# A change to a kernel

A Trainium2 kernel in Tile for eight cores. Each change is traced through the code before it is run; then its result is given, and at the end why.

## The inputs

From the reference program:

~~~python
kernel_name = 'mk_adj_preln_d2_adj_r2_7ee320'
~~~

The reference program's inputs, by name, type and shape, before any split over the cores:

~~~text
x: bfloat16 [8192, 128]
adj: bfloat16 [8192, 8192]
L0_gnn_W: bfloat16 [128, 128]
L0_gnn_b: bfloat16 [128]
L1_gnn_gcn_w: bfloat16 [128, 128]
L1_gnn_gcn_b: bfloat16 [128]
L1_gnn_ln_g: bfloat16 [128]
L1_gnn_ln_b: bfloat16 [128]
L1_gnn_w_in: bfloat16 [128, 512]
L1_gnn_conv_w: bfloat16 [256, 4]
L1_gnn_conv_b: bfloat16 [256]
L1_gnn_w_xp: bfloat16 [256, 40]
L1_gnn_w_dt: bfloat16 [8, 256]
L1_gnn_b_dt: bfloat16 [256]
L1_gnn_A_log: bfloat16 [256, 16]
L1_gnn_D_skip: bfloat16 [256]
L1_gnn_w_out: bfloat16 [256, 128]
~~~

## The kernel

This version passes the check below. Parts that the changes do not touch are left out, as marked.

~~~python
from collections import deque
import numpy as np
import concourse.bass as bass
import concourse.tile as tile
from concourse import mybir
from concourse.masks import make_identity
BF = mybir.dt.bfloat16
F32 = mybir.dt.float32
AF = mybir.ActivationFunctionType
ALU = mybir.AluOpType
PSUM = bass.MemoryType.PSUM
def input_shard_spec():
    return {}
def kernel(tc, ins, outs):
    nc = tc.nc
    V, S, G, T = nc.vector, nc.scalar, nc.gpsimd, nc.tensor
    x, adj, out = ins["x"], ins["adj"], outs[0]
    W0, b0 = ins["L0_gnn_W"], ins["L0_gnn_b"]
    gcn_w, gcn_b = ins["L1_gnn_gcn_w"], ins["L1_gnn_gcn_b"]
    ln_g, ln_b = ins["L1_gnn_ln_g"], ins["L1_gnn_ln_b"]
    w_in, conv_w, conv_b = ins["L1_gnn_w_in"], ins["L1_gnn_conv_w"], ins["L1_gnn_conv_b"]
    w_xp, w_dt, b_dt = ins["L1_gnn_w_xp"], ins["L1_gnn_w_dt"], ins["L1_gnn_b_dt"]
# ... lines 23 to 27 left out
    NW = len(waves)
    wof = {b: (w, j) for w, bl in enumerate(waves) for j, b in enumerate(bl)}
    NB = [len(bl) for bl in waves]
    rv = [nc.dram_tensor(f"rv{b}", [4, 16, 8, 128], BF, kind="Internal") for b in range(8)]
    bcr = [nc.dram_tensor(f"bcr{b}", [32, 8, 128], BF, kind="Internal") for b in range(8)]
    oall = [nc.dram_tensor(f"oall{b}", [8, 128, 128], BF, kind="Internal") for b in range(8)]
    mask_c = nc.inline_tensor(np.array([[0.0]] + [[1.0]] * 7, np.float32))
    per = tc.alloc_tile_pool(name="per", bufs=1)
    big = tc.alloc_tile_pool(name="big", bufs=1)
    BB = 64 * 128 * 2
    adjT = [big.tile([128, 64, NB[w] * 128], BF, name=f"adjT{w}", offset=waves[w][0] * BB) for w in range(NW)]
    haloT = per.tile([128, 64, 24], BF, name="haloT")
    h2all = per.tile([128, 8, 1024], BF, name="h2all")
    x1 = per.tile([128, 8, 128], F32, name="x1")
    ident = per.tile([128, 128], BF, name="ident")
    identf = per.tile([128, 128], F32, name="identf")
    yr = [per.tile([128, 2, 128], BF, name=f"yr{b}") for b in range(8)]
    drecv = [y[0:8, :, :].rearrange("p h t -> p (h t)").bitcast(F32) for y in yr]
    epsc = per.tile([128, 2], F32, name="epsc")
    WT = per.tile([128, 128], BF, name="WT")
    gw = per.tile([128, 128], BF, name="gw")
    b0bc = per.tile([128, 128], BF, name="b0bc")
    Wk = per.tile([128, 4, 256], BF, name="Wk")
    wz = per.tile([128, 256], BF, name="wz")
    wbc = per.tile([128, 2, 32], BF, name="wbc")
    wo = per.tile([128, 2, 128], BF, name="wo")
    vec = per.tile([128, 15], F32, name="vec")
    vb = per.tile([128, 9], BF, name="vb")
    Asc = per.tile([128, 4], F32, name="Asc")
    mask = per.tile([128, 1], F32, name="mask")
    selY = per.tile([128, 32], BF, name="selY")
    Cm = per.tile([128, 128], BF, name="Cm")
    J1 = per.tile([128, 128], BF, name="J1")
    dinv_own = per.tile([128, 8], F32, name="dinv_own")
    dinv = per.tile([128, 8, 8], F32, name="dinv")
    rr = per.tile([128, 8], F32, name="rr")
    h3h = per.tile([128, 24], BF, name="h3h")
    W2 = per.tile([128, 2, 256], BF, name="W2")
    mb = per.tile([128, 1], F32, name="mb")
    SO = 7 * BB
    wnat = big.tile([128, 128], BF, name="wnat", offset=SO)
    wxc = big.tile([128, 256], BF, name="wxc", offset=SO + 256)
    cwb = big.tile([128, 1024], BF, name="cwb", offset=SO + 768)
    wxp = big.tile([128, 2, 40], BF, name="wxp", offset=SO + 3072)
    wdt = big.tile([8, 256], BF, name="wdt", offset=SO + 3328)
    wxT = big.tile([8, 2, 128], BF, name="wxT", offset=SO + 3840)
    av = big.tile([128, 4], BF, name="av", offset=SO + 2816)
    ae = big.tile([128, 4], F32, name="ae", offset=SO + 2848)
    gb, gv, bv = vec[:, 0:1], vec[:, 1:2], vec[:, 2:3]
    cb, ncb, zb, nzb, bdt, Dk = vec[:, 3:5], vec[:, 5:7], vec[:, 7:9], vec[:, 9:11], vec[:, 11:13], vec[:, 13:15]
    hp = tc.alloc_tile_pool(name="hp", bufs=1)
    hall = hp.tile([128, 8, 1024], BF, name="hall")
    xo = hp.tile([128, 8, 128], BF, name="xo")
    h0 = hp.tile([128, 8, 128], BF, name="h0")
    shared = [hall[:], h2all[:]] + [y[:] for y in yr]
    shared += [t[:, :, :, :] for t in rv] + [t[:, :, :] for t in bcr] + [t[:, :, :] for t in oall]
    with tc.collective(replica_groups=[list(range(8))], shared_outs=shared, sems=16 + 4 * 8) as cc, tc.manual_schedule():
        sems = list(cc.sems)
        make_identity(nc, ident[:])
        make_identity(nc, identf[:])
# ... lines 88 to 90 left out
        G.tensor_tensor(Cm[:], ident[:], J1[:], op=ALU.subtract)
        idv = ident[:].rearrange("p (g d) -> p g d", g=4)
        G.tensor_add(selY[:], idv[:, 0, :], idv[:, 1, :])
        G.tensor_add(selY[:], selY[:], idv[:, 2, :])
        G.tensor_add(selY[:], selY[:], idv[:, 3, :])
        with tc.tile_pool(name="warm", bufs=1, space=PSUM) as wps:
            wt_ = wps.tile([128, 128], BF, name="wt_")
            for _ in range(40):
                T.transpose(wt_[:], ident[:], ident[:])
        def rstd(dst, src, eps):
            S.activation(dst, src, AF.Ln, bias=epsc[:, 0:1] if eps == 1e-5 else epsc[:, 1:2])
            S.activation(dst, dst, AF.Exp, scale=-0.5)
        lp = tc.alloc_tile_pool(name="ln0", bufs=1)
        xv = x[:, :].rearrange("(b c p) m -> c p b m", c=8, p=128)
        st0 = lp.tile([128, 8, 6], F32, name="st0")
        mv0 = lp.tile([128, 8, 2], F32, name="mv0")
# ... lines 107 to 117 left out
        def send_h0(p):
            sl = slice(p * 256, p * 256 + 256)
            sm_ = sems[0] if p == 0 else sems[12 + p]
            inc = cc.remote_dma_broadcast_einops(hall[:, :, sl], h0[:, 2 * p:2 * p + 2, :].rearrange("p b f -> p (b f)"),
                                                 remote_sem=sm_, repeat="R p c -> S p R c")
            cc.wait_inc(sm_, inc, acquire=[hall[:, :, sl]])
        Av = A_log[:, :].rearrange("(h s p) (g i) -> s h g p i", h=2, s=8, g=4)
        small = deque([
# ... lines 126 to 144 left out
        def load_small():
            if small:
                o, i = small.popleft()
                nc.sync.dma_start(out=o, in_=i)
        def setup_t(ps):
            T.transpose(ps[:, 0:64].bitcast(BF), wnat[:], ident[:])
            for h in range(2):
                T.transpose(ps[0:8, 64 + h * 64:128 + h * 64].bitcast(BF), wxp[:, h, 0:8], ident[:])
            V.tensor_copy(WT[:], ps[:, 0:64].bitcast(BF))
            V.tensor_copy(wxT[:].rearrange("p h c -> p (h c)"), ps[0:8, 64:192].bitcast(BF))
        def setup_wk(k):
            cwv = cwb[:].rearrange("p (c k) -> p k c", k=4)
            G.tensor_tensor(Wk[:, k, :], wxc[:], cwv[:, k, :], op=ALU.mult)
        def setup_wbc():
            for h in range(2):
                for w in range(2):
                    G.tensor_copy(wbc[:, h, :].rearrange("p (g w i) -> p w g i", g=4, w=2)[:, w, :, :],
                                  wxp[:, h, 8 + 16 * w:24 + 16 * w].rearrange("p (g i) -> p g i", g=4))
        def setup_w2(ps):
            for h in range(2):
                T.matmul(ps[:, h * 256:h * 256 + 256], lhsT=wxT[:, h, :], rhs=wdt[:], start=True, stop=True)
            V.tensor_copy(W2[:].rearrange("p h c -> p (h c)"), ps[:])
        def setup_vec():
            V.tensor_copy(vec[:, 0:3], vb[:, 0:3])
            V.tensor_copy(bdt, vb[:, 7:9])
            S.activation(ae[:], av[:], AF.Exp)
            V.tensor_scalar(Asc[:], ae[:], -1.0, 0.0, op0=ALU.mult, op1=ALU.add)
            V.tensor_scalar(mb[:], mask[:], -1.0, bv, op0=ALU.add, op1=ALU.mult)
        def setup_bias(ps):
            lb = vb[:, 2:3]
            for h in range(2):
# ... lines 176 to 185 left out
        acc0 = tc.alloc_tile_pool(name="acc0", bufs=1, space=PSUM)
        a0A = acc0.tile([128, 4, 128], F32, name="a0A")
        a0B = acc0.tile([128, 2, 128], F32, name="a0B")
        a0C = acc0.tile([128, 2, 128], F32, name="a0C")
        a0 = [a0A[:, 0:2, :], a0A[:, 2:4, :], a0B[:], a0C[:]]
        npool = tc.alloc_tile_pool(name="nat", bufs=5)
        sm = tc.alloc_tile_pool(name="sm", bufs=2)
        tps = tc.alloc_tile_pool(name="tp", bufs=2, space=PSUM)
        dps = tc.alloc_tile_pool(name="dps", bufs=1, space=PSUM)
        def hblk(c, b):
            return hall[:, c, b * 128:(b + 1) * 128]
        def arhs(q, b):
            w, j = wof[b]
            return adjT[w][:, q, j * 128:(j + 1) * 128]
        started = set()
        def mm0(s, p):
            bank = (0, 0, 0, 0, 1, 1, 2, 2)[p]
            first = bank not in started
            started.add(bank)
            for c in range(8):
                T.matmul(a0[p // 2][:, p % 2, :], lhsT=hblk(c, s), rhs=arhs(s * 8 + c, p), start=first and c == 0,
                         stop=(s == 7 and c == 7), skip_group_check=True)
        pend = deque()
        def drain(n):
            while pend and n > 0:
                mm0(*pend.popleft())
                n -= 1
        dsums = {}
        def load(b, kc):
            nt = npool.tile([128, 2048], BF, name="nt")
            cs = slice(kc * 2048, kc * 2048 + 2048)
            nc.sync.dma_start(out=nt[:], in_=adv[bass.ds(pid, 1), b, :, cs].rearrange("a p m -> (a p) m"))
            return nt
        hnat = big.tile([24, 8192], BF, name="hnat", offset=6 * BB)
        def load_halo():
            nc.sync.dma_start(out=hnat[0:3, :], in_=adh[bass.ds((pid + 63) % 64, 1), 125:128, :].rearrange("a p m -> (a p) m"))
            nc.sync.dma_start(out=hnat[3:24, :], in_=adh[bass.ds(pid + 7, 7, step=8), 125:128, :])
        jkA = h2all[:, 0:2, :].rearrange("p c f -> p (c f)")
        jkD = h2all[:, 2:4, :].rearrange("p c f -> p (c f)")
        def degree(b, kc, nt):
            if kc == 0:
                dsums[b] = sm.tile([128, 5], F32, name="dp")
# ... lines 228 to 238 left out
        def transp(b, kc, nt):
            pt = tps.tile([128, 16, 128], BF, name="pt")
            pts[b, kc] = pt
            rows = 128 if b < 8 else 24
            for c in range(16):
                o = c * 128 + (kc * 2048 if b == 8 else 0)
                T.transpose(pt[:, c, 0:rows], nt[0:rows, o:o + 128], ident[0:rows, 0:rows])
        def evac(b, kc):
            pt = pts.pop((b, kc))
            qs = slice(kc * 16, kc * 16 + 16)
            if b < 8:
                w, j = wof[b]
                V.tensor_copy(adjT[w][:, qs, j * 128:(j + 1) * 128], pt[:])
            else:
                V.tensor_copy(haloT[:, qs, :], pt[:, :, 0:24])
        def sum_d(b):
            dsum = sm.tile([128, 1], F32, name="dsum")
# ... lines 256 to 258 left out
            rss[b] = sm.tile([128, 1], F32, name="rs")
# ... lines 260 to 262 left out
        rss = {}
        def prescale(lo, hi):
            sb = sqd[:, lo:hi].unsqueeze(2).to_broadcast([128, hi - lo, 128])
            G.tensor_tensor(x1[:, lo:hi, :], xo[:, lo:hi, :], sb, op=ALU.mult)
            G.tensor_tensor(Bb[:, lo:hi, :], b0bc[:].unsqueeze(1).to_broadcast([128, hi - lo, 128]), sb, op=ALU.mult)
        sqd = lp.tile([128, 8], F32, name="sqd")
        epd = lp.tile([128, 8], F32, name="epd")
        Bb = lp.tile([128, 8, 128], BF, name="Bb")
        drt = {}
        def send_pe(b):
            drt[b] = dps.tile([128, 512], F32, name="dr")
            T.matmul(drt[b][0:1, 0:128], lhsT=rss[b][:], rhs=identf[:], start=True, stop=True)
        def send_d(b):
            dsend = sm.tile([1, 128], F32, name="dsend")
            V.tensor_copy(dsend[:], drt.pop(b)[0:1, 0:128])
            inc = cc.remote_dma_broadcast_einops(drecv[b], dsend[:], remote_sem=sems[1 + b],
                                                 repeat="R p c -> S (R p) c")
            cc.wait_inc(sems[1 + b], inc, acquire=[drecv[b]])
        def recv_pe(b):
            drt[b] = dps.tile([128, 512], F32, name="dr")
            T.transpose(drt[b][:, 128:136], drecv[b], identf[0:8, 0:8])
        def recv_d(b):
            V.tensor_copy(dinv[:, b, :], drt.pop(b)[:, 128:136])
            if b == 7:
                for c in range(8):
                    V.tensor_scalar(hblk(c, b), hblk(c, b), dinv[:, b, c:c + 1], 0.0, op0=ALU.mult, op1=ALU.add)
            else:
                hb = hall[:, :, b * 128:(b + 1) * 128]
                G.tensor_tensor(hb, hb, dinv[:, b, :].unsqueeze(2).to_broadcast([128, 8, 128]), op=ALU.mult)
        known, loaded = [], []
        def know(b):
            known.append(b)
            for p in loaded:
                pend.append((b, p))
        def have(b):
            loaded.append(b)
            for k in known:
                pend.append((k, b))
# ... lines 301 to 303 left out
        def load_upto(n):
            nonlocal nload
            while nload < min(n, 32):
                nts[order[nload]] = load(*order[nload])
                nload += 1
# ... lines 309 to 314 left out
        for t, (b, kc) in enumerate(order):
# ... lines 316 to 351 left out
            if t == 11:
                setup_t(dps.tile([128, 512], F32, name="dr"))
# ... lines 354 to 357 left out
            if t == 15:
                setup_w2(dps.tile([128, 512], F32, name="dr"))
            if t == 23:
                setup_bias(dps.tile([128, 512], F32, name="dr"))
# ... lines 362 to 365 left out
        def by_p():
            rest = sorted(pend, key=lambda sp: sp[1])
            pend.clear()
            pend.extend(rest)
# ... lines 370 to 384 left out
        st = lp.tile([128, 8, 6], F32, name="st1")
        mv = lp.tile([128, 8, 2], F32, name="mv1")
        h2 = h0
        s0 = lp.tile([128, 8, 128], BF, name="s0")
        def epi(p):
            bs = (2 * p, 2 * p + 1)
            po = tps.tile([128, 2, 128], F32, name="po", tag="pt")
# ... lines 392 to 409 left out
            inc = cc.remote_dma_broadcast_einops(h2all[:, :, sl], h2[:, pr, :].rearrange("p b f -> p (b f)"),
                                                 remote_sem=sems[9 + p], repeat="R p c -> S p R c")
            cc.wait_inc(sems[9 + p], inc, acquire=[h2all[:, :, sl]])
        drain(len([1 for sp in pend if sp[1] < 4]))
        for b in range(4):
# ... lines 415 to 435 left out
        fr = tc.alloc_tile_pool(name="fr", bufs=1, reuse_waits="tile")
        keep = tc.alloc_tile_pool(name="keep", bufs=1, reuse_waits="tile")
        sc = tc.alloc_tile_pool(name="sc", bufs=2, reuse_waits="tile")
        ps = tc.alloc_tile_pool(name="ps1", bufs=1, space=PSUM, reuse_waits="tile")
        uD, sz = {}, {}
        l1q, a1s = deque(), {}
        def l1_start(w):
            n = NB[w] * 128
            a1s[w] = ps.tile([128, 256], F32, name="a1")
            def one(q):
                b, c = q // 8, q % 8
                T.matmul(a1s[w][:, 0:n], lhsT=h2all[:, c, b * 128:(b + 1) * 128], rhs=adjT[w][:, q, :],
                         start=(q == 0), stop=(q == 63))
            for q in range(64):
                l1q.append((one, q))
        def l1fill(k):
            while k > 0 and l1q:
                f, q = l1q.popleft()
                f(q)
                k -= 1
        def front(w):
            bl, nb_ = waves[w], NB[w]
            n = nb_ * 128
            m = n + 24 if w == 0 else n
            fills = ([5, 6, 24, 24, 64] if w == 0 else [4, 4, 14, 14, 28]) if w < 2 else [0] * 5
            if w == 0:
                l1_start(0)
                a1h = ps.tile([128, 256], F32, name="a1h", tag="HX")
                for q in range(64):
                    b, c = q // 8, q % 8
                    l1fill(1)
                    T.matmul(a1h[:, 0:24], lhsT=h2all[:, c, b * 128:(b + 1) * 128], rhs=haloT[:, q, :],
                             start=(q == 0), stop=(q == 63))
            l1fill(100)
            a1 = a1s[w]
            s1 = fr.tile([128, 256], BF, name="s1")
            S.activation(s1[:, 0:n], a1[:, 0:n], AF.Copy)
            if w == 0:
                S.activation(s1[:, n:m], a1h[:, 0:24], AF.Copy)
            if w + 1 < NW:
                l1_start(w + 1)
            hps = ps.tile([128, 256], F32, name="hps", tag="HX")
            T.matmul(hps[:, 0:m], lhsT=gw[:], rhs=s1[:, 0:m], start=True, stop=True)
            l1fill(fills[0])
            hr = fr.tile([128, 256], BF, name="hr")
            S.activation(hr[:, 0:m], hps[:, 0:m], AF.Relu, bias=gb)
            yield
            cv = ps.tile([128, 2, 256], F32, name="cv", tag="HC")
            cen, var = cv[:, 0, :], cv[:, 1, :]
            T.matmul(cen[:, 0:m], lhsT=Cm[:], rhs=hr[:, 0:m], start=True, stop=True, skip_group_check=True)
            l1fill(fills[1])
            sq = fr.tile([128, 256], BF, name="sq")
            S.activation(sq[:, 0:m], cen[:, 0:m], AF.Square)
            yield
            T.matmul(var[:, 0:m], lhsT=J1[:], rhs=sq[:, 0:m], start=True, stop=True, skip_group_check=True)
            l1fill(fills[2])
            rs = fr.tile([128, 256], F32, name="rs")
            rstd(rs[:, 0:m], var[:, 0:m], 1e-5)
            yield
            h3 = fr.tile([128, 2, 131], BF, name="h3")
            if w == 0:
                V.scalar_tensor_tensor(h3h[:], cen[:, n:m], gv, rs[:, n:m], op0=ALU.mult, op1=ALU.mult)
            V.scalar_tensor_tensor(h3[:, 0:nb_, 3:131], cen[:, 0:n].rearrange("p (j t) -> p j t", t=128), gv,
                                   rs[:, 0:n].rearrange("p (j t) -> p j t", t=128), op0=ALU.mult, op1=ALU.mult)
            if w == 0:
                V.tensor_scalar(h3h[:, 0:3], h3h[:, 0:3], mask[:, 0:1], mb[:, 0:1], op0=ALU.mult, op1=ALU.add)
            V.tensor_copy(h3[:, 0:nb_, 0:3], h3h[:, bl[0] * 3:bl[0] * 3 + nb_ * 3].rearrange("p (j r) -> p j r", r=3))
            xc = ps.tile([128, 2, 2, 128], F32, name="xc")
            zp = ps.tile([128, 2, 2, 128], F32, name="zp")
            for h in range(2):
                for j in range(nb_):
                    for tap in range(4):
                        T.matmul(xc[:, h, j, :], lhsT=Wk[:, tap, h * 128:(h + 1) * 128], rhs=h3[:, j, tap:tap + 128],
                                 start=(tap == 0), stop=(tap == 3))
            for h in range(2):
                T.matmul(zp[:, h, 0:nb_, :], lhsT=wz[:, h * 128:(h + 1) * 128], rhs=h3[:, 0:nb_, 3:131], start=True, stop=True)
            l1fill(fills[3])
            yield
            e1 = fr.tile([128, 2, 2, 128], F32, name="e1")
            e1v = e1[:, :, 0:nb_, :]
            for h in range(2):
                S.activation(e1[:, h, 0:nb_, :], xc[:, h, 0:nb_, :], AF.Exp, scale=-1.0, bias=ncb[:, h:h + 1])
            S.activation(e1v, e1v, AF.Ln, bias=1.0)
            S.activation(e1v, e1v, AF.Exp, scale=-1.0)
            yield
            u = fr.tile([128, 2, 2, 128], BF, name="u")
            for h in range(2):
                V.scalar_tensor_tensor(u[:, h, 0:nb_, :], xc[:, h, 0:nb_, :], cb[:, h:h + 1], e1[:, h, 0:nb_, :],
                                       op0=ALU.add, op1=ALU.mult)
            dbc = ps.tile([32, 256], F32, name="dbc", tag="HX")
            for h in range(2):
                T.matmul(dbc[:, 0:n], lhsT=wbc[:, h, :], rhs=u[:, h, 0:nb_, :], start=(h == 0), stop=(h == 1))
            dtp = ps.tile([128, 2, 256], F32, name="dtp", tag="D")
            for j in range(2):
                for h in range(2):
                    T.matmul(dtp[:, j, 0:n], lhsT=W2[:, h, j * 128:(j + 1) * 128], rhs=u[:, h, 0:nb_, :], start=(h == 0), stop=(h == 1))
            l1fill(fills[4])
            yield
            bcs = fr.tile([32, 2, 128], BF, name="bcs")
            S.activation(bcs[:, 0:nb_, :], dbc[:, 0:n].rearrange("p (j t) -> p j t", t=128), AF.Copy)
            for j, b in enumerate(bl):
                sm_ = sems[17 + 4 * b]
                inc = cc.remote_dma_broadcast_einops(bcr[b][:, :, :], bcs[:, j, :], remote_sem=sm_, repeat="R p t -> S p R t")
                cc.wait_inc(sm_, inc, acquire=[bcr[b][:, :, :]])
            ab = fr.tile([128, 2, 256], F32, name="ab")
            rl = fr.tile([128, 2, 256], F32, name="rl", tag="e1")
            for h in range(2):
                S.activation(ab[:, h, 0:n], dtp[:, h, 0:n], AF.Abs, bias=bdt[:, h:h + 1])
            S.activation(ab[:, :, 0:n], ab[:, :, 0:n], AF.Exp, scale=-1.0)
            S.activation(ab[:, :, 0:n], ab[:, :, 0:n], AF.Ln, bias=1.0)
            if w > 0:
                for h in range(2):
                    S.activation(rl[:, h, 0:n], dtp[:, h, 0:n], AF.Relu, bias=bdt[:, h:h + 1])
            yield
            for h in range(2 if w == 0 else 0):
                V.tensor_scalar(rl[:, h, 0:n], dtp[:, h, 0:n], bdt[:, h:h + 1], 0.0, op0=ALU.add, op1=ALU.max)
            dtw = fr.tile([128, 4, 2, 128], BF, name="dtw")
            V.tensor_tensor(dtw[:, 0:2, 0:nb_, :], ab[:, :, 0:n].rearrange("p h (j t) -> p h j t", t=128),
                            rl[:, :, 0:n].rearrange("p h (j t) -> p h j t", t=128), op=ALU.add)
            V.tensor_tensor(dtw[:, 2:4, 0:nb_, :], dtw[:, 0:2, 0:nb_, :], u[:, :, 0:nb_, :], op=ALU.mult)
            for j, b in enumerate(bl):
                sm_ = sems[16 + 4 * b]
                inc = cc.remote_dma_broadcast_einops(rv[b][:, :, :, :], dtw[:, :, j, :], remote_sem=sm_,
                                                     rearrange="R (S p) q t -> S q p R t", sizes=dict(p=16))
                cc.wait_inc(sm_, inc, acquire=[rv[b][:, :, :, :]])
            yield
            e2 = fr.tile([128, 2, 2, 128], F32, name="e2", tag="e1")
            e2v = e2[:, :, 0:nb_, :]
            for h in range(2):
                S.activation(e2[:, h, 0:nb_, :], zp[:, h, 0:nb_, :], AF.Exp, scale=-1.0, bias=nzb[:, h:h + 1])
            S.activation(e2v, e2v, AF.Ln, bias=1.0)
            S.activation(e2v, e2v, AF.Exp, scale=-1.0)
            uD[w] = keep.tile([128, 2, nb_, 128], BF, name=f"uD{w}")
            for h in range(2):
                S.activation(uD[w][:, h, :, :], u[:, h, 0:nb_, :], AF.Copy, scale=Dk[:, h:h + 1])
            yield
            sz[w] = keep.tile([128, 2, nb_, 128], BF, name=f"sz{w}")
            for h in range(2):
                V.scalar_tensor_tensor(sz[w][:, h, :, :], zp[:, h, 0:nb_, :], zb[:, h:h + 1], e2[:, h, 0:nb_, :],
                                       op0=ALU.add, op1=ALU.mult)
            yield
        hst, blk, ats, hcs, bbs, yps, ysbs, ops, obs = {}, {}, {}, {}, {}, {}, {}, {}, {}
        for b in range(8):
            blk[b] = [None, None, None]
        def scan_load_dt(b):
            rvv = rv[b][:, :, :, :].rearrange("(x h) p r t -> (h p) x (r t)", x=2)
            dwt = sc.tile([128, 2, 1024], BF, name="dwt")
            for g in range(4):
                nc.sync.dma_start(out=dwt[g * 32:g * 32 + 32, :, :], in_=rvv)
            blk[b][0] = dwt
        def scan_load_bc(b, wq):
            bcv = bcr[b][:, :, :].rearrange("(g w i) r t -> g w i (r t)", w=2, g=4)
            BC = big.tile([128, 4, 1024], BF, name=f"BC{b}{wq}", offset=(b % 2) * 2 * BB + wq * 8192)
            for g in range(4):
                nc.sync.dma_start(out=BC[g * 32:g * 32 + 32, :, :],
                                  in_=bcv[g, wq].unsqueeze(0).to_broadcast([32, 4, 1024]))
            blk[b][1 + wq] = BC
        def step_exp(n):
            b, i = n // 4, n % 4
            ats[n] = big.tile([128, 1024], F32, name=f"a{n}", offset=BB + (n % 3) * 4096)
            S.activation(ats[n][:], blk[b][0][:, 0, :], AF.Exp, scale=Asc[:, i:i + 1])
        POOLBB = (1, 4, 6)
        def on_pool(n):
            return n >= 4 and n % 8 in POOLBB
        def step_bb(n):
            b, i = n // 4, n % 4
            if on_pool(n):
                bbs[n] = big.tile([128, 1024], BF, name=f"bb{n}", offset=BB + 12288 + (n % 8 == 4) * 2048)
            else:
                bbs[n] = sc.tile([128, 1024], BF, name="bb", bufs=1)
            (G if on_pool(n) else V).tensor_tensor(bbs[n][:], blk[b][0][:, 1, :], blk[b][1][:, i, :], op=ALU.mult)
        def step_scan(n):
            b, i = n // 4, n % 4
            if b % 2 == 0:
                h_ = sc.tile([128, 1024], BF, name=f"h{i}", bufs=1)
            else:
                h_ = big.tile([128, 1024], BF, name=f"hb{n}", offset=3 * BB + i * 2048)
            init = 0.0 if b == 0 else hst[n - 4][:, 1023:1024]
            V.tensor_tensor_scan(h_[:], ats[n][:], bbs[n][:], init, op0=ALU.mult, op1=ALU.add)
            hst[n] = h_
        def step_hc(n):
            b, i = n // 4, n % 4
            if n % 4 < 2:
                hcs[n] = big.tile([128, 1024], BF, name=f"hc{n}", offset=3 * BB + 12288 + (n % 4) * 2048)
            else:
                hcs[n] = sc.tile([128, 1024], BF, name="hc", bufs=2)
            G.tensor_tensor(hcs[n][:], hst[n][:], blk[b][2][:, i, :], op=ALU.mult)
        def step_y(n):
            b, i = n // 4, n % 4
            if i == 0:
                yps[b] = ps.tile([32, 2, 512], F32, name="yp")
            for q in range(2):
                T.matmul(yps[b][:, q, :], lhsT=selY[:], rhs=hcs[n][:, q * 512:(q + 1) * 512], start=(i == 0), stop=(i == 3))
        def y_out(b):
            ysb = big.tile([32, 8, 128], BF, name=f"ysb{b}", offset=3 * BB + 8192 + (b % 2) * 2048)
            S.activation(ysb[:].rearrange("p r t -> p (r t)"), yps[b][:].rearrange("p q t -> p (q t)"), AF.Copy)
            sm_ = sems[18 + 4 * b]
            inc = cc.remote_dma_broadcast_einops(yr[b][:], ysb[:], remote_sem=sm_,
                                                 rearrange="R (h p) S t -> S (R p) h t", sizes=dict(h=2))
            cc.wait_inc(sm_, inc, acquire=[yr[b][:]])
        def tail_a(b):
            w, j = wof[b]
            gt = fr.tile([128, 2, 128], BF, name="gt")
            V.tensor_tensor(gt[:], yr[b][:], uD[w][:, :, j, :], op=ALU.add)
            V.tensor_tensor(gt[:], gt[:], sz[w][:, :, j, :], op=ALU.mult)
            ops[b] = ps.tile([128, 128], F32, name="op", tag="HX")
            for h in range(2):
                T.matmul(ops[b][:], lhsT=gt[:, h, :], rhs=wo[:, h, :], start=(h == 0), stop=(h == 1))
        def tail_b(b):
            ob = fr.tile([128, 128], BF, name="ob")
            V.tensor_tensor(ob[:], ops[b][:], x1[:, b, :], op=ALU.add)
            sm_ = sems[19 + 4 * b]
            inc = cc.remote_dma_broadcast_einops(oall[b][:, :, :], ob[:], remote_sem=sm_, repeat="R p f -> S R p f")
            cc.wait_inc(sm_, inc, acquire=[oall[b][:, :, :]])
        def store(b):
            nc.sync.dma_start(out=out[b * 1024:(b + 1) * 1024, :].rearrange("(p r) f -> p (r f)", p=128),
                              in_=oall[b][:, :, :].rearrange("r p c -> (r p c)").rearrange("(q z) -> q z", q=128))
        fronts = [front(w) for w in range(NW)]
        def stages(*ws):
            for w in ws:
                next(fronts[w], None)
        stages(0, 0, 0, 0, 0, 0, 0)
        scan_load_bc(0, 0)
        stages(0)
        scan_load_dt(0)
        scan_load_bc(0, 1)
        stages(1, 1, 1, 0, 1, 0, 1)
        step_exp(0)
        step_exp(1)
        todo = {0: (1, 1, 2), 1: (1, 2, 2), 2: (1, 2), 3: (1, 2), 4: (2, 2), 5: (2,), 6: (2,), 7: (2,)}
        for w_, n_ in ((3, 5), (4, 13)):
            for k in range(10):
                todo[n_ + k] = todo.get(n_ + k, ()) + (w_,)
        LY = 3
        for n in range(32):
# ... lines 671 to 687 left out
            stages(*todo.get(n, ()))
# ... lines 689 to 711 left out
~~~

## The check

Each version is built for the chip and then run in the instruction-level simulator with its race detector on. The run must end, and the outputs must be finite and agree with the reference within bounds. A version can fail by a data race, a semaphore race, a deadlock, NaN or inf, wrong values, a read of memory that it has not written, or a refusal by the build. The simulator fills memory that was never written with NaN and refuses most reads of bytes that still belong to an earlier tile. Tile gives a tile its slot at its first write; tiles of one tag take their slots in the order in which the code first writes them, while other ready work may be reordered; a deadlock over slots is found when the kernel is built.

## Change 1, to the kernel above

~~~diff
--- before.py
+++ after.py
@@ -41,8 +41,11 @@
     x1 = per.tile([128, 8, 128], F32, name="x1")
     ident = per.tile([128, 128], BF, name="ident")
     identf = per.tile([128, 128], F32, name="identf")
-    yr = [per.tile([128, 2, 128], BF, name=f"yr{b}") for b in range(8)]
-    drecv = [y[0:8, :, :].rearrange("p h t -> p (h t)").bitcast(F32) for y in yr]
+    yrall = per.tile([128, 9, 2, 128], BF, name="yrall")
+    yr = [yrall[:, b, :, :] for b in range(8)]
+    drecv = [yrall[0:8, b, :, :].rearrange("p h t -> p (h t)").bitcast(F32) for b in range(8)]
+    dtr = yrall[0:32, 1:9, :, :].rearrange("p (x b) h t -> p x (b h) t", x=2)
+    selR = per.tile([32, 128], BF, name="selR")
     epsc = per.tile([128, 2], F32, name="epsc")
     WT = per.tile([128, 128], BF, name="WT")
     gw = per.tile([128, 128], BF, name="gw")
@@ -79,9 +82,9 @@
     hall = hp.tile([128, 8, 1024], BF, name="hall")
     xo = hp.tile([128, 8, 128], BF, name="xo")
     h0 = hp.tile([128, 8, 128], BF, name="h0")
-    shared = [hall[:], h2all[:]] + [y[:] for y in yr]
+    shared = [hall[:], h2all[:], yrall[:]]
     shared += [t[:, :, :, :] for t in rv] + [t[:, :, :] for t in bcr] + [t[:, :, :] for t in oall]
-    with tc.collective(replica_groups=[list(range(8))], shared_outs=shared, sems=16 + 4 * 8) as cc, tc.manual_schedule():
+    with tc.collective(replica_groups=[list(range(8))], shared_outs=shared, sems=16 + 4 * 8 + 1) as cc, tc.manual_schedule():
         sems = list(cc.sems)
         make_identity(nc, ident[:])
         make_identity(nc, identf[:])
@@ -90,6 +93,7 @@
         V.memset(J1[:], 1.0 / 128)
         G.tensor_tensor(Cm[:], ident[:], J1[:], op=ALU.subtract)
         idv = ident[:].rearrange("p (g d) -> p g d", g=4)
+        G.tensor_copy(selR[:].rearrange("p (g d) -> p g d", g=4), idv[0:32, 0, :].unsqueeze(1).to_broadcast([32, 4, 32]))
         G.tensor_add(selY[:], idv[:, 0, :], idv[:, 1, :])
         G.tensor_add(selY[:], selY[:], idv[:, 2, :])
         G.tensor_add(selY[:], selY[:], idv[:, 3, :])
@@ -438,142 +442,198 @@
         sc = tc.alloc_tile_pool(name="sc", bufs=2, reuse_waits="tile")
         ps = tc.alloc_tile_pool(name="ps1", bufs=1, space=PSUM, reuse_waits="tile")
         uD, sz = {}, {}
-        l1q, a1s = deque(), {}
-        def l1_start(w):
+        l1q = deque()
+        a1 = ps.tile([128, 2, 256], F32, name="a1")
+        def l1_queue(w):
             n = NB[w] * 128
-            a1s[w] = ps.tile([128, 256], F32, name="a1")
             def one(q):
                 b, c = q // 8, q % 8
-                T.matmul(a1s[w][:, 0:n], lhsT=h2all[:, c, b * 128:(b + 1) * 128], rhs=adjT[w][:, q, :],
-                         start=(q == 0), stop=(q == 63))
+                T.matmul(a1[:, w % 2, 0:n], lhsT=h2all[:, c, b * 128:(b + 1) * 128], rhs=adjT[w][:, q, :],
+                         start=(q == 0), stop=(q == 63), skip_group_check=True)
             for q in range(64):
-                l1q.append((one, q))
+                l1q.append((w, one, q))
         def l1fill(k):
             while k > 0 and l1q:
-                f, q = l1q.popleft()
+                _, f, q = l1q.popleft()
                 f(q)
                 k -= 1
-        def front(w):
+        def l1flush(w):
+            while l1q and l1q[0][0] <= w:
+                l1fill(1)
+        first = {}
+        def tiles(w):
+            if w == 1:
+                return first
+            big_ = 280 if w == 0 else 256
+            d = dict(
+                s1=fr.tile([128, 280], BF, name="s1"), hr=fr.tile([128, 280], BF, name="hr"),
+                sq=fr.tile([128, 280], BF, name="sq"), rs=fr.tile([128, 280], F32, name="rs"),
+                h3=fr.tile([128, 2, 131], BF, name="h3"), dtw=fr.tile([128, 4, 2, 128], BF, name="dtw"),
+                bcs=fr.tile([32, 2, 128], BF, name="bcs"), ab=fr.tile([128, 2, 256], F32, name="ab"),
+                rl=fr.tile([128, 2, 256], F32, name="rl"), u=fr.tile([128, 2, 2, 128], BF, name="u", bufs=2))
+            if w == 0:
+                first.update(d)
+                return first
+            return d
+        def front(w, fills=(0, 0, 0, 0)):
             bl, nb_ = waves[w], NB[w]
             n = nb_ * 128
             m = n + 24 if w == 0 else n
-            fills = ([5, 6, 24, 24, 64] if w == 0 else [4, 4, 14, 14, 28]) if w < 2 else [0] * 5
+            co = 152 if w == 1 else 0
+            j0 = 1 if w == 1 else 0
+            js = slice(j0, j0 + nb_)
+            ms = slice(co, co + m)
+            ns = slice(co, co + n)
+            ds_ = slice(j0 * 128, j0 * 128 + n)
+            d = tiles(w)
+            s1, hr, sq, rs, h3, u, bcs, ab, rl, dtw = (d[k] for k in ("s1", "hr", "sq", "rs", "h3", "u", "bcs", "ab", "rl", "dtw"))
             if w == 0:
-                l1_start(0)
-                a1h = ps.tile([128, 256], F32, name="a1h", tag="HX")
+                d["HX"] = ps.tile([128, 512], F32, name="HX")
+                a1h = d["HX"][:, 0:24]
                 for q in range(64):
                     b, c = q // 8, q % 8
                     l1fill(1)
-                    T.matmul(a1h[:, 0:24], lhsT=h2all[:, c, b * 128:(b + 1) * 128], rhs=haloT[:, q, :],
-                             start=(q == 0), stop=(q == 63))
-            l1fill(100)
-            a1 = a1s[w]
-            s1 = fr.tile([128, 256], BF, name="s1")
-            S.activation(s1[:, 0:n], a1[:, 0:n], AF.Copy)
+                    T.matmul(a1h, lhsT=h2all[:, c, b * 128:(b + 1) * 128], rhs=haloT[:, q, :],
+                             start=(q == 0), stop=(q == 63), skip_group_check=True)
+                for k in range(1, NW):
+                    l1_queue(k)
+            l1flush(w)
+            S.activation(s1[:, ns], a1[:, w % 2, 0:n], AF.Copy)
             if w == 0:
-                S.activation(s1[:, n:m], a1h[:, 0:24], AF.Copy)
-            if w + 1 < NW:
-                l1_start(w + 1)
-            hps = ps.tile([128, 256], F32, name="hps", tag="HX")
-            T.matmul(hps[:, 0:m], lhsT=gw[:], rhs=s1[:, 0:m], start=True, stop=True)
+                S.activation(s1[:, n:m], a1h, AF.Copy)
+            if w < 2:
+                hps = d["HX"][:, 24 + co:24 + co + m]
+            else:
+                hps = ps.tile([128, 512], F32, name="HX")[:, 0:m]
             l1fill(fills[0])
-            hr = fr.tile([128, 256], BF, name="hr")
-            S.activation(hr[:, 0:m], hps[:, 0:m], AF.Relu, bias=gb)
-            yield
-            cv = ps.tile([128, 2, 256], F32, name="cv", tag="HC")
-            cen, var = cv[:, 0, :], cv[:, 1, :]
-            T.matmul(cen[:, 0:m], lhsT=Cm[:], rhs=hr[:, 0:m], start=True, stop=True, skip_group_check=True)
+            T.matmul(hps, lhsT=gw[:], rhs=s1[:, ms], start=True, stop=True, skip_group_check=True)
+            yield
+            S.activation(hr[:, ms], hps, AF.Relu, bias=gb)
+            if w != 1:
+                d["HC"] = ps.tile([128, 512], F32, name="HC")
+            co_, vo = ((0, 152), (304, 0), (0, 256))[min(w, 2)]
+            cen, var = d["HC"][:, co_:co_ + m], d["HC"][:, vo:vo + m]
             l1fill(fills[1])
-            sq = fr.tile([128, 256], BF, name="sq")
-            S.activation(sq[:, 0:m], cen[:, 0:m], AF.Square)
-            yield
-            T.matmul(var[:, 0:m], lhsT=J1[:], rhs=sq[:, 0:m], start=True, stop=True, skip_group_check=True)
+            T.matmul(cen, lhsT=Cm[:], rhs=hr[:, ms], start=True, stop=True, skip_group_check=True)
+            yield
+            S.activation(sq[:, ms], cen, AF.Square)
             l1fill(fills[2])
-            rs = fr.tile([128, 256], F32, name="rs")
-            rstd(rs[:, 0:m], var[:, 0:m], 1e-5)
-            yield
-            h3 = fr.tile([128, 2, 131], BF, name="h3")
+            T.matmul(var, lhsT=J1[:], rhs=sq[:, ms], start=True, stop=True, skip_group_check=True)
+            yield
+            rstd(rs[:, ms], var, 1e-5)
+            yield
             if w == 0:
                 V.scalar_tensor_tensor(h3h[:], cen[:, n:m], gv, rs[:, n:m], op0=ALU.mult, op1=ALU.mult)
-            V.scalar_tensor_tensor(h3[:, 0:nb_, 3:131], cen[:, 0:n].rearrange("p (j t) -> p j t", t=128), gv,
-                                   rs[:, 0:n].rearrange("p (j t) -> p j t", t=128), op0=ALU.mult, op1=ALU.mult)
+            V.scalar_tensor_tensor(h3[:, js, 3:131], cen[:, 0:n].rearrange("p (j t) -> p j t", t=128), gv,
+                                   rs[:, ns].rearrange("p (j t) -> p j t", t=128), op0=ALU.mult, op1=ALU.mult)
             if w == 0:
                 V.tensor_scalar(h3h[:, 0:3], h3h[:, 0:3], mask[:, 0:1], mb[:, 0:1], op0=ALU.mult, op1=ALU.add)
-            V.tensor_copy(h3[:, 0:nb_, 0:3], h3h[:, bl[0] * 3:bl[0] * 3 + nb_ * 3].rearrange("p (j r) -> p j r", r=3))
-            xc = ps.tile([128, 2, 2, 128], F32, name="xc")
-            zp = ps.tile([128, 2, 2, 128], F32, name="zp")
-            for h in range(2):
-                for j in range(nb_):
+            V.tensor_copy(h3[:, js, 0:3], h3h[:, bl[0] * 3:bl[0] * 3 + nb_ * 3].rearrange("p (j r) -> p j r", r=3))
+            if w != 1:
+                d["xc"] = ps.tile([128, 2, 2, 128], F32, name="xc")
+            xc = d["xc"]
+            l1fill(fills[3])
+            for h in range(2):
+                for j in range(j0, j0 + nb_):
                     for tap in range(4):
                         T.matmul(xc[:, h, j, :], lhsT=Wk[:, tap, h * 128:(h + 1) * 128], rhs=h3[:, j, tap:tap + 128],
-                                 start=(tap == 0), stop=(tap == 3))
-            for h in range(2):
-                T.matmul(zp[:, h, 0:nb_, :], lhsT=wz[:, h * 128:(h + 1) * 128], rhs=h3[:, 0:nb_, 3:131], start=True, stop=True)
-            l1fill(fills[3])
-            yield
-            e1 = fr.tile([128, 2, 2, 128], F32, name="e1")
-            e1v = e1[:, :, 0:nb_, :]
-            for h in range(2):
-                S.activation(e1[:, h, 0:nb_, :], xc[:, h, 0:nb_, :], AF.Exp, scale=-1.0, bias=ncb[:, h:h + 1])
+                                 start=(tap == 0), stop=(tap == 3), skip_group_check=True)
+            yield
+            if w != 1:
+                d["e1"] = fr.tile([128, 2, 2, 128], F32, name="e1")
+            e1 = d["e1"]
+            e1v = e1[:, :, js, :]
+            for h in range(2):
+                S.activation(e1[:, h, js, :], xc[:, h, js, :], AF.Exp, scale=-1.0, bias=ncb[:, h:h + 1])
             S.activation(e1v, e1v, AF.Ln, bias=1.0)
             S.activation(e1v, e1v, AF.Exp, scale=-1.0)
             yield
-            u = fr.tile([128, 2, 2, 128], BF, name="u")
-            for h in range(2):
-                V.scalar_tensor_tensor(u[:, h, 0:nb_, :], xc[:, h, 0:nb_, :], cb[:, h:h + 1], e1[:, h, 0:nb_, :],
+            for h in range(2):
+                V.scalar_tensor_tensor(u[:, h, js, :], xc[:, h, js, :], cb[:, h:h + 1], e1[:, h, js, :],
                                        op0=ALU.add, op1=ALU.mult)
-            dbc = ps.tile([32, 256], F32, name="dbc", tag="HX")
-            for h in range(2):
-                T.matmul(dbc[:, 0:n], lhsT=wbc[:, h, :], rhs=u[:, h, 0:nb_, :], start=(h == 0), stop=(h == 1))
-            dtp = ps.tile([128, 2, 256], F32, name="dtp", tag="D")
+            if w < 2:
+                do = (304, 0)[w]
+                dbc = d["HX"][0:32, do:do + n]
+            else:
+                dbc = ps.tile([128, 512], F32, name="dbc", tag="HX")[0:32, 0:n]
+            for h in range(2):
+                T.matmul(dbc, lhsT=wbc[:, h, :], rhs=u[:, h, js, :], start=(h == 0), stop=(h == 1), skip_group_check=True)
+            if w != 1:
+                d["D"] = ps.tile([128, 2, 256], F32, name="D")
+            dtp = d["D"]
             for j in range(2):
                 for h in range(2):
-                    T.matmul(dtp[:, j, 0:n], lhsT=W2[:, h, j * 128:(j + 1) * 128], rhs=u[:, h, 0:nb_, :], start=(h == 0), stop=(h == 1))
-            l1fill(fills[4])
-            yield
-            bcs = fr.tile([32, 2, 128], BF, name="bcs")
-            S.activation(bcs[:, 0:nb_, :], dbc[:, 0:n].rearrange("p (j t) -> p j t", t=128), AF.Copy)
+                    T.matmul(dtp[:, j, ds_], lhsT=W2[:, h, j * 128:(j + 1) * 128], rhs=u[:, h, js, :],
+                             start=(h == 0), stop=(h == 1), skip_group_check=True)
+            yield
+            if w == 0:
+                V.tensor_copy(bcs[:, js, :], dbc.rearrange("p (j t) -> p j t", t=128))
+            else:
+                S.activation(bcs[:, js, :], dbc.rearrange("p (j t) -> p j t", t=128), AF.Copy)
             for j, b in enumerate(bl):
                 sm_ = sems[17 + 4 * b]
-                inc = cc.remote_dma_broadcast_einops(bcr[b][:, :, :], bcs[:, j, :], remote_sem=sm_, repeat="R p t -> S p R t")
+                inc = cc.remote_dma_broadcast_einops(bcr[b][:, :, :], bcs[:, j0 + j, :], remote_sem=sm_, repeat="R p t -> S p R t")
                 cc.wait_inc(sm_, inc, acquire=[bcr[b][:, :, :]])
-            ab = fr.tile([128, 2, 256], F32, name="ab")
-            rl = fr.tile([128, 2, 256], F32, name="rl", tag="e1")
-            for h in range(2):
-                S.activation(ab[:, h, 0:n], dtp[:, h, 0:n], AF.Abs, bias=bdt[:, h:h + 1])
-            S.activation(ab[:, :, 0:n], ab[:, :, 0:n], AF.Exp, scale=-1.0)
-            S.activation(ab[:, :, 0:n], ab[:, :, 0:n], AF.Ln, bias=1.0)
-            if w > 0:
-                for h in range(2):
-                    S.activation(rl[:, h, 0:n], dtp[:, h, 0:n], AF.Relu, bias=bdt[:, h:h + 1])
-            yield
-            for h in range(2 if w == 0 else 0):
-                V.tensor_scalar(rl[:, h, 0:n], dtp[:, h, 0:n], bdt[:, h:h + 1], 0.0, op0=ALU.add, op1=ALU.max)
-            dtw = fr.tile([128, 4, 2, 128], BF, name="dtw")
-            V.tensor_tensor(dtw[:, 0:2, 0:nb_, :], ab[:, :, 0:n].rearrange("p h (j t) -> p h j t", t=128),
-                            rl[:, :, 0:n].rearrange("p h (j t) -> p h j t", t=128), op=ALU.add)
-            V.tensor_tensor(dtw[:, 2:4, 0:nb_, :], dtw[:, 0:2, 0:nb_, :], u[:, :, 0:nb_, :], op=ALU.mult)
-            for j, b in enumerate(bl):
+            for h in range(2):
+                S.activation(ab[:, h, ds_], dtp[:, h, ds_], AF.Abs, bias=bdt[:, h:h + 1])
+            S.activation(ab[:, :, ds_], ab[:, :, ds_], AF.Exp, scale=-1.0)
+            S.activation(ab[:, :, ds_], ab[:, :, ds_], AF.Ln, bias=1.0)
+            for h in range(2):
+                if w == 0:
+                    V.tensor_scalar(rl[:, h, ds_], dtp[:, h, ds_], bdt[:, h:h + 1], 0.0, op0=ALU.add, op1=ALU.max)
+                else:
+                    S.activation(rl[:, h, ds_], dtp[:, h, ds_], AF.Relu, bias=bdt[:, h:h + 1])
+            yield
+            V.tensor_tensor(dtw[:, 0:2, js, :], ab[:, :, ds_].rearrange("p h (j t) -> p h j t", t=128),
+                            rl[:, :, ds_].rearrange("p h (j t) -> p h j t", t=128), op=ALU.add)
+            if w == 0:
+                send_first(dtw, 0)
+            V.tensor_tensor(dtw[:, 2:4, js, :], dtw[:, 0:2, js, :], u[:, :, js, :], op=ALU.mult)
+            if w == 0:
+                send_first(dtw, 1)
+            for j, b in enumerate(bl if w else ()):
                 sm_ = sems[16 + 4 * b]
-                inc = cc.remote_dma_broadcast_einops(rv[b][:, :, :, :], dtw[:, :, j, :], remote_sem=sm_,
+                inc = cc.remote_dma_broadcast_einops(rv[b][:, :, :, :], dtw[:, :, j0 + j, :], remote_sem=sm_,
                                                      rearrange="R (S p) q t -> S q p R t", sizes=dict(p=16))
                 cc.wait_inc(sm_, inc, acquire=[rv[b][:, :, :, :]])
             yield
+            zp = ps.tile([128, 2, 2, 128], F32, name="zp")
+            for h in range(2):
+                T.matmul(zp[:, h, :, :], lhsT=wz[:, h * 128:(h + 1) * 128], rhs=h3[:, :, 3:131], start=True, stop=True)
             e2 = fr.tile([128, 2, 2, 128], F32, name="e2", tag="e1")
-            e2v = e2[:, :, 0:nb_, :]
-            for h in range(2):
-                S.activation(e2[:, h, 0:nb_, :], zp[:, h, 0:nb_, :], AF.Exp, scale=-1.0, bias=nzb[:, h:h + 1])
-            S.activation(e2v, e2v, AF.Ln, bias=1.0)
-            S.activation(e2v, e2v, AF.Exp, scale=-1.0)
-            uD[w] = keep.tile([128, 2, nb_, 128], BF, name=f"uD{w}")
-            for h in range(2):
-                S.activation(uD[w][:, h, :, :], u[:, h, 0:nb_, :], AF.Copy, scale=Dk[:, h:h + 1])
-            yield
-            sz[w] = keep.tile([128, 2, nb_, 128], BF, name=f"sz{w}")
-            for h in range(2):
-                V.scalar_tensor_tensor(sz[w][:, h, :, :], zp[:, h, 0:nb_, :], zb[:, h:h + 1], e2[:, h, 0:nb_, :],
+            for h in range(2):
+                S.activation(e2[:, h, :, :], zp[:, h, :, :], AF.Exp, scale=-1.0, bias=nzb[:, h:h + 1])
+            S.activation(e2[:], e2[:], AF.Ln, bias=1.0)
+            S.activation(e2[:], e2[:], AF.Exp, scale=-1.0)
+            k = bl[0] // 2
+            uD[k] = keep.tile([128, 2, 2, 128], BF, name=f"uD{k}")
+            for h in range(2):
+                S.activation(uD[k][:, h, :, :], u[:, h, :, :], AF.Copy, scale=Dk[:, h:h + 1])
+            yield
+            sz[k] = keep.tile([128, 2, 2, 128], BF, name=f"sz{k}")
+            for h in range(2):
+                V.scalar_tensor_tensor(sz[k][:, h, :, :], zp[:, h, :, :], zb[:, h:h + 1], e2[:, h, :, :],
                                        op0=ALU.add, op1=ALU.mult)
             yield
+        def send_first(dtw, x_):
+            sm_ = sems[16 if x_ == 0 else 48]
+            inc = cc.remote_dma_broadcast_einops(dtr[:, x_, :, :], dtw[:, 2 * x_:2 * x_ + 2, 0, :], remote_sem=sm_,
+                                                 rearrange="R (S p) h t -> S (h p) R t", sizes=dict(p=16))
+            cc.wait_inc(sm_, inc, acquire=[dtr[:, x_, :, :]])
+        def spread_first():
+            dt0 = ps.tile([128, 2, 512], F32, name="dt0", tag="yp")
+            for q in range(2):
+                T.matmul(dt0[:, q, :], lhsT=selR[:], rhs=dtr[:, 0, q * 4:q * 4 + 4, :], start=True, stop=True)
+            xq = [ps.tile([128, 512], F32, name="xq", tag=t_) for t_ in ("zp", "HC")]
+            for q in range(2):
+                T.matmul(xq[q][:], lhsT=selR[:], rhs=dtr[:, 1, q * 4:q * 4 + 4, :], start=True, stop=True)
+            return dt0, xq
+        def keep_first(dt0, xq):
+            dwt = sc.tile([128, 2, 1024], BF, name="dwt")
+            V.tensor_copy(dwt[:, 1, 0:512], xq[0][:])
+            V.tensor_copy(dwt[:, 1, 512:1024], xq[1][:])
+            blk[0][0] = dwt
+            blk[0].append(dt0)
         hst, blk, ats, hcs, bbs, yps, ysbs, ops, obs = {}, {}, {}, {}, {}, {}, {}, {}, {}
         for b in range(8):
             blk[b] = [None, None, None]
@@ -583,17 +643,19 @@
             for g in range(4):
                 nc.sync.dma_start(out=dwt[g * 32:g * 32 + 32, :, :], in_=rvv)
             blk[b][0] = dwt
-        def scan_load_bc(b, wq):
+        def scan_load_bc(b, wq, lo=0, hi=4, eng=None):
             bcv = bcr[b][:, :, :].rearrange("(g w i) r t -> g w i (r t)", w=2, g=4)
-            BC = big.tile([128, 4, 1024], BF, name=f"BC{b}{wq}", offset=(b % 2) * 2 * BB + wq * 8192)
+            if lo == 0:
+                blk[b][1 + wq] = big.tile([128, 4, 1024], BF, name=f"BC{b}{wq}", offset=(b % 2) * 2 * BB + wq * 8192)
+            BC = blk[b][1 + wq]
             for g in range(4):
-                nc.sync.dma_start(out=BC[g * 32:g * 32 + 32, :, :],
-                                  in_=bcv[g, wq].unsqueeze(0).to_broadcast([32, 4, 1024]))
-            blk[b][1 + wq] = BC
+                (eng or nc.sync).dma_start(out=BC[g * 32:g * 32 + 32, lo:hi, :],
+                                           in_=bcv[g, wq, lo:hi].unsqueeze(0).to_broadcast([32, hi - lo, 1024]))
         def step_exp(n):
             b, i = n // 4, n % 4
             ats[n] = big.tile([128, 1024], F32, name=f"a{n}", offset=BB + (n % 3) * 4096)
-            S.activation(ats[n][:], blk[b][0][:, 0, :], AF.Exp, scale=Asc[:, i:i + 1])
+            src = blk[b][0][:, 0, :] if b else blk[b][3][:].rearrange("p q t -> p (q t)")
+            S.activation(ats[n][:], src, AF.Exp, scale=Asc[:, i:i + 1])
         POOLBB = (1, 4, 6)
         def on_pool(n):
             return n >= 4 and n % 8 in POOLBB
@@ -630,13 +692,13 @@
             ysb = big.tile([32, 8, 128], BF, name=f"ysb{b}", offset=3 * BB + 8192 + (b % 2) * 2048)
             S.activation(ysb[:].rearrange("p r t -> p (r t)"), yps[b][:].rearrange("p q t -> p (q t)"), AF.Copy)
             sm_ = sems[18 + 4 * b]
-            inc = cc.remote_dma_broadcast_einops(yr[b][:], ysb[:], remote_sem=sm_,
+            inc = cc.remote_dma_broadcast_einops(yr[b], ysb[:], remote_sem=sm_,
                                                  rearrange="R (h p) S t -> S (R p) h t", sizes=dict(h=2))
-            cc.wait_inc(sm_, inc, acquire=[yr[b][:]])
+            cc.wait_inc(sm_, inc, acquire=[yr[b]])
         def tail_a(b):
-            w, j = wof[b]
+            w, j = b // 2, b % 2
             gt = fr.tile([128, 2, 128], BF, name="gt")
-            V.tensor_tensor(gt[:], yr[b][:], uD[w][:, :, j, :], op=ALU.add)
+            V.tensor_tensor(gt[:], yr[b], uD[w][:, :, j, :], op=ALU.add)
             V.tensor_tensor(gt[:], gt[:], sz[w][:, :, j, :], op=ALU.mult)
             ops[b] = ps.tile([128, 128], F32, name="op", tag="HX")
             for h in range(2):
@@ -650,22 +712,38 @@
         def store(b):
             nc.sync.dma_start(out=out[b * 1024:(b + 1) * 1024, :].rearrange("(p r) f -> p (r f)", p=128),
                               in_=oall[b][:, :, :].rearrange("r p c -> (r p c)").rearrange("(q z) -> q z", q=128))
-        fronts = [front(w) for w in range(NW)]
-        def stages(*ws):
-            for w in ws:
+        fills = {0: (20, 14, 14, 16), 1: (0, 10, 0, 16)}
+        l1_queue(0)
+        fronts = [front(w, fills.get(w, (0, 0, 0, 0))) for w in range(NW)]
+        SN = {}
+        def go(w, seq):
+            for ch in seq:
                 next(fronts[w], None)
-        stages(0, 0, 0, 0, 0, 0, 0)
-        scan_load_bc(0, 0)
-        stages(0)
-        scan_load_dt(0)
-        scan_load_bc(0, 1)
-        stages(1, 1, 1, 0, 1, 0, 1)
+                SN[w] = SN.get(w, "") + ch
+        go(0, "ABCDE")
+        go(1, "A")
+        go(0, "F")
+        go(1, "B")
+        go(0, "G")
+        go(1, "C")
+        go(0, "H")
+        scan_load_bc(0, 0, 0, 2)
+        go(1, "D")
+        go(0, "I")
+        go(1, "EF")
+        scan_load_bc(0, 0, 2, 4, nc.scalar)
+        scan_load_bc(0, 1, 0, 4, nc.scalar)
+        l1fill(16)
+        go(1, "G")
+        first_ = spread_first()
+        keep_first(*first_)
         step_exp(0)
+        go(1, "H")
         step_exp(1)
-        todo = {0: (1, 1, 2), 1: (1, 2, 2), 2: (1, 2), 3: (1, 2), 4: (2, 2), 5: (2,), 6: (2,), 7: (2,)}
-        for w_, n_ in ((3, 5), (4, 13)):
-            for k in range(10):
-                todo[n_ + k] = todo.get(n_ + k, ()) + (w_,)
+        go(2, "A")
+        todo = {0: ("1I", "2B", "2C", "2D"), 1: ("2E", "2F"), 2: ("2G", "2H"), 3: ("2I",), 4: ("1J",), 5: ("1K", "2J"), 6: ("2K", "3A"),
+                7: ("3B", "3C", "3D"), 8: ("3E", "3F"), 9: ("3G", "3H"), 10: ("3I",), 11: ("3J",), 12: ("3K",),
+                13: ("4A",), 14: ("4B", "4C", "4D"), 15: ("4E", "4F"), 16: ("4G", "4H"), 17: ("4I",), 18: ("4J",), 19: ("4K",)}
         LY = 3
         for n in range(32):
             b, i = n // 4, n % 4
@@ -685,7 +763,8 @@
                 step_bb(n)
             step_scan(n)
             l1fill(13)
-            stages(*todo.get(n, ()))
+            for st_ in todo.get(n, ()):
+                go(int(st_[0]), st_[1])
             if i == 2 and b >= 1:
                 y_out(b - 1)
             if i == 1 and b < 7:
~~~

### Trace

1. Inventory, in diff order.
 - `yr` and `drecv` become views of `yrall` [128,9,2,128]. `dtr` views slots 1..8 on partitions 0..31. `selR` [32,128] is new.
 - `shared` takes `yrall`, and one semaphore is added (index 48).
 - A GpSimd copy fills `selR`.
 - `a1` becomes one bank with two halves. `l1q` carries wave numbers, and `l1flush` is new.
 - `tiles(w)` lets waves 0 and 1 share one set of `fr` tiles; only `u` has `bufs=2`.
 - `front` now has stages A..K. HX, HC, xc and D are shared by waves 0 and 1. The `zp` matmuls move from the xc stage to stage J.
 - `send_first`, `spread_first` and `keep_first` replace `scan_load_dt(0)`. `scan_load_bc` loads partial ranges, and block 0's `step_exp` reads PSUM.
 - `uD`/`sz` are indexed by block pair. The driver and `todo` are rewritten.

2. Waves. Their definition is left out. The constants `co = 152` and `h3[:, js, ...]` with `j0 = 1` fit waves [0], [1], [2,3], [4,5], [6,7]: n = 128 and m = 152 for wave 0, 128 for wave 1, 256 afterwards.

3. `dtr` layout. Slots 1..8 split as x=2, b=4, h=2, giving [32,2,8,128]. Core R's slice has partition (h p) = h*16+p, which is the row order of `scan_load_dt`'s `"(x h) p r t -> (h p) x (r t)"`. `selR` repeats `idv[0:32, 0, :]` four times, so output row g*32+d takes input row d. The rhs width is 4*128 = 512, one bank. Row order and sizes agree.

4. Does `dtr` collide with `drecv` or `yr` across cores? A core reaches `send_first` only after its layer 1 matmuls consumed `h2all` from every core, and those values depend on the degree scaling that read `drecv`. `y_out(0)` writes slot 0, outside `dtr`. `y_out(1)` needs `rv[1]` from all cores. That is sent in "1I", whose DVE work follows `keep_first`'s copies, which wait for the xq matmuls, issued after the dt0 matmuls. The Trainium skill states that matmuls complete in program order, so both reads of `dtr` have ended.

5. `a1` halves. Could wave w+2 overwrite a half before it is read? Fills before 1A are 20+14+14+16 = 64, exactly wave 1. Before 2A, 10+16+16 = 42 of wave 2 are done and `l1flush(2)` adds 22. With `l1fill(13)` per step, wave 3 ends during n=4 and wave 4 begins in half 0, already read in 2A. Wave 3's half 1 is read in 3A at n=6. A start clears written bits over the bank, not data, as the Trainium skill's PSUM page says, and no group there is open when another starts. The halves hold.

6. HX and HC columns.
 - HX: a1h 0..24, hps 24..176 then 176..304, dbc 304..432 then 0..128. Wave 1's dbc overwrites columns last read in 0B.
 - HC: cen 0..152, var 152..304, then cen 304..432 and var 0..128. The last overwrites cen of wave 0, read in 0E; 1C is written after 0E. Each group is finished before the next starts in its bank.

7. PSUM space. a1, HX, HC, xc, zp and D take one bank each and yp/dt0 takes two: eight in all, as in the old version. xq in zp and HC is drained by `keep_first` before 2B or 1J writes those tags.

8. `fr` slots, run along the driver order: 0ABCDE, 1A, 0F, 1B, 0G, 1C, 0H, 1D, 0I, 1EF, 1G, 1H, 2A; then n=0: 1I 2B 2C 2D; n=1: 2E 2F; n=2: 2G 2H; n=3: 2I; n=4: 1J; n=5: 1K 2J.
 - s1, hr, sq, rs: last read by 1E at the latest, rewritten from 2A to 2D after their own last reads. Free.
 - dtw, ab, rl: last used in 1I, rewritten in 2H and 2I. Free.
 - e1: last read in 1G, rewritten in 2F. e2 in 1J takes the slot after 2G has read it.
 - u: the first set is still read in 1J by `S.activation(uD[k][:, h, :, :], u[:, h, :, :], ...)`, after 2G writes the new u. `bufs=2` closes that.
 - h3: `h3=fr.tile([128, 2, 131], BF, name="h3")` has no `bufs`, and the pool says `bufs=1`. Is the first h3 dead by 2E?

9. Following h3. Stage 1J holds `T.matmul(zp[:, h, :, :], ..., rhs=h3[:, :, 3:131], ...)`, and here `h3` is the set shared by waves 0 and 1. Front 0 is never advanced to J, so this is the first set's last read, written at n=4. Stage 2E, at n=1, writes the second h3 through `V.scalar_tensor_tensor(h3[:, js, 3:131], ...)`. One slot exists, so that write needs the first h3 released, hence wave 1's zp matmuls finished.

10. The other side of the cycle. In 2E, `xc` matmuls read the new h3 on TensorE. `tc.manual_schedule()` puts the written order in force, so the zp matmuls of 1J stand behind them in the in-order matmul stream. DVE's 2E write waits for 1J's matmuls, while TensorE reaches those only after 2E's xc matmuls, which wait for that DVE write. The old front issued zp in the same stage as h3, before the next wave's h3. The move of zp to J removed that order.

11. Could reordering open it? The zp matmuls would be ready early if moved ahead of 2E, with both h3 halves written and xq drained. A scheduler free to hoist them would escape, but the manual schedule is stated on the line that opens the body. Later pairs show no cycle: 2J at n=5 precedes 3E at n=8, and 3J at n=11 precedes 4E at n=15.

12. Weighing. The remote copy's split of `(h p)` on the destination depends on a helper not printed; no fault is shown there. Left-out loop lines around `step_exp` and `step_y` are not judged. The h3 slot cycle is independent of data and timing under the written order, and would be met at build, before any simulation. The forecast is a deadlock over the single h3 slot between 2E and 1J.

Verdict before the run: it deadlocks (chance of passing: 8 in 100).

### Result

The version was refused by the build.

~~~text
ValueError: Not enough space for pool "sm" with 1.1875 kb per partition, max_allocated=0 in MemoryType.SB. There was 0.75 kb per partition left
Pool allocated at kernel.py:223
~~~

## Trying a fix

The message says pool "sm" wants 1.1875 kb per partition where 0.75 kb is left. The request is 1216 bytes: two 512-byte slots of `dsend`, and two 32-byte slots each of `dp`, `dsum` and `rs`. What ran it short is in `per`: `yrall` has a ninth slot, 512 bytes more than the eight `yr` tiles, and `selR` adds 256. Without those 768 bytes 1.5 kb would be left. A repair must find 448 bytes. Taking the ninth slot back would let `y_out(0)` of one core overwrite rows of `dtr` a slower core still reads, so `dsend` goes to one slot: "sm" then wants 704 of 768 bytes. Steps 8 to 10 also hold, hidden behind this: 2E needs the single `h3` slot that 1J still reads. A second slot of `h3` is needed.

~~~diff
--- before.py
+++ after.py
@@ -278,5 +278,5 @@
             T.matmul(drt[b][0:1, 0:128], lhsT=rss[b][:], rhs=identf[:], start=True, stop=True)
         def send_d(b):
-            dsend = sm.tile([1, 128], F32, name="dsend")
+            dsend = sm.tile([1, 128], F32, name="dsend", bufs=1)
             V.tensor_copy(dsend[:], drt.pop(b)[0:1, 0:128])
             inc = cc.remote_dma_broadcast_einops(drecv[b], dsend[:], remote_sem=sems[1 + b],
@@ -469,5 +469,5 @@
                 s1=fr.tile([128, 280], BF, name="s1"), hr=fr.tile([128, 280], BF, name="hr"),
                 sq=fr.tile([128, 280], BF, name="sq"), rs=fr.tile([128, 280], F32, name="rs"),
-                h3=fr.tile([128, 2, 131], BF, name="h3"), dtw=fr.tile([128, 4, 2, 128], BF, name="dtw"),
+                h3=fr.tile([128, 2, 131], BF, name="h3", bufs=2), dtw=fr.tile([128, 4, 2, 128], BF, name="dtw"),
                 bcs=fr.tile([32, 2, 128], BF, name="bcs"), ab=fr.tile([128, 2, 256], F32, name="ab"),
                 rl=fr.tile([128, 2, 256], F32, name="rl"), u=fr.tile([128, 2, 2, 128], BF, name="u", bufs=2))
~~~

"sm" fits with 64 bytes to spare. A `dsend` copy then waits only for the previous send's read, which needs nothing later. With two `h3` slots, 2E writes beside the first set, and 3E comes after 1J. The later pools want about 46176 bytes, likely some hundred less than is free once the early pools are released. Left-out release lines, left-out driver lines around the HX tag and the `(h p)` destination of `send_first` remain risks. Chance of passing: 60 in 100.

The patched version passed the check.

The pass confirms that one `dsend` slot makes "sm" fit. It does not show the `h3` hunk was needed: no run tested it alone. The patched version was not run on a chip. The patch cures the space fault; it gives up the second `dsend` buffer, so a copy waits for the previous send's read. Building `selR` in a later pool would not suffice alone: it frees 256 of the 448 bytes. The forecast's later-pool total rests partly on left-out lines. What was said above of the ninth slot is not borne out by the printed order. `y_out(0)` is written at n=6, and its ScalarE copy stands behind `step_exp(4)`, which needs `rv[1]` from every core. Each core sends `rv[1]` in 1I, after `keep_first`'s copies, so its reads of `dtr` have ended by then. Laying `dtr` over slots 0 to 7 would free 512 bytes, enough for the missing 448; no run tried it.

## Why change 1 failed

The rule that decides is that a pool must fit in what the pools alive with it leave of each partition; it comes from the message. A tile of few partitions, such as `selR`, still takes its columns on all 128. Before the change `sm` had 320 bytes to spare, and that slack protected its unchanged lines.

The `h3` fault was never reached by a run. Its rule is that a tile's first write waits for the last reader of the slot it takes, so under a manual schedule a reader that stands later in the written order, behind work on its engine that needs that write, closes a cycle.

On a chip. The build refuses this version, so no program exists and nothing reaches a chip.

The trace in hindsight. No step summed SBUF. Step 1 recorded `yrall` as [128,9,2,128] and `selR` as new without counting bytes; step 7 added up PSUM banks only, and step 8 counted slots rather than space. It was assumed that the SBUF still held everything.

The printed tiles show otherwise. In the old kernel `per` takes 34592 bytes, `big` 131072, `hp` 20480, `nat` 20480, the printed `lp` tiles 4672 and `sm` 1216: 212512 in all. The Trainium skill's SBUF page gives about 208 KiB usable, about 212,800 bytes. That leaves about 300, less than the 768 added, even before any unprinted tile.

Steps 9 to 11 describe a second fault, the single `h3` slot between 2E and 1J. The build stopped over space, so no run showed it; it is likely real. The patched version does not have it, because `h3` there has `bufs=2`. Step 12 named the wrong failure as the one met first. The counts in steps 5 and 6 hold.

To carry over. When a change adds or enlarges a tile in any SBUF pool, add up in padded bytes every SBUF pool alive with it, including the earlier phase's pools. Here 768 added bytes were enough to refuse a small pool allocated later.
